# A change to a kernel

A Trainium2 kernel in raw Bass. Each change is traced through the code before it is run; then its result is given, and at the end why.

## The inputs

From the reference program:

~~~python
kernel_name = 'mk_gnn_preln_d1_gnn_r8_fca230'
_drawn_inputs = setup_inputs
def setup_inputs(seed: int=0):
    np.random.seed(seed)
    _w = jnp.asarray
    def _rec_inputs():
        import jax
        import jax.numpy as jnp
        _gk = jax.random.key(seed)
        x = -0.000202 + 1 * jax.random.normal(jax.random.fold_in(_gk, 1), (6250, 64), jnp.float32)
        _s = jax.random.randint(jax.random.fold_in(_gk, 2), (100000,), 0, 6250, jnp.int32)
        _d = jax.random.randint(jax.random.fold_in(_gk, 3), (100000,), 0, 6250, jnp.int32)
        _loop = jnp.arange(6250, dtype=jnp.int32)
        src = jnp.concatenate([_s, _d, _loop])
        dst = jnp.concatenate([_d, _s, _loop])
        _o = jnp.argsort(dst, stable=True)
        src = src[_o]
        dst = dst[_o]
        edge_attr_64 = -5.16925e-05 + 1.00005 * jax.random.normal(jax.random.fold_in(_gk, 11), (206250, 64), jnp.float32)
        return (x, src, dst, edge_attr_64)
    x, src, dst, edge_attr_64 = _rec_inputs()
    def _L0_gnn_setup():
        import jax, jax.numpy as jnp
        import numpy as np
        N_NODES = 12500
        N_EDGES = 200000
        D = 64
        key = jax.random.key(seed)
        ks = jax.random.split(key, 7)
        x = jax.random.normal(ks[0], (N_NODES, D), dtype=jnp.float32)
        edge_index = jax.random.randint(ks[1], (2, N_EDGES), 0, N_NODES, dtype=jnp.int64)
        edge_attr = jax.random.normal(ks[2], (N_EDGES, D), dtype=jnp.float32)
        s = 1.0 / np.sqrt(D)
        W1 = jax.random.normal(ks[3], (D, D), dtype=jnp.float32) * s
        b1 = jnp.zeros((D,), dtype=jnp.float32)
        W2 = jax.random.normal(ks[4], (D, D), dtype=jnp.float32) * s
        b2 = jnp.zeros((D,), dtype=jnp.float32)
        return {'x': x, 'edge_index': edge_index, 'edge_attr': edge_attr, 'W1': W1, 'b1': b1, 'W2': W2, 'b2': b2}
    _L0_gnn_all = _L0_gnn_setup()
    _L0_gnn_in = {k: v for k, v in _L0_gnn_all.items() if k in ('W1', 'b1', 'W2', 'b2')}
    del _L0_gnn_all
    return {'x': x, 'src': src, 'dst': dst, 'edge_attr_64': edge_attr_64, 'L0_gnn_W1': _L0_gnn_in['W1'], 'L0_gnn_b1': _L0_gnn_in['b1'], 'L0_gnn_W2': _L0_gnn_in['W2'], 'L0_gnn_b2': _L0_gnn_in['b2']}
def setup_inputs(seed=0):
    import zlib
    import numpy as np
    out = dict(_drawn_inputs(seed))
    spreads = {'L0_gnn_b1': (0.0, 0.8), 'L0_gnn_b2': (0.0, 0.8)}
    factors = {}
    for name, (base, spread) in spreads.items():
        noise = np.random.default_rng([zlib.crc32(name.encode()), seed]).standard_normal(out[name].shape)
        drawn = base * np.exp(spread * noise) if base else spread * noise
        out[name] = jnp.asarray(drawn.astype(out[name].dtype))
    for name, factor in factors.items():
        out[name] = (out[name] * factor).astype(out[name].dtype)
    return out
~~~

## The kernel

This version passes the check below. Parts that the changes do not touch are left out, as marked.

~~~python
from contextlib import ExitStack
import numpy as np
import concourse.bass as bass
from concourse import mybir
from concourse.alu_op_type import AluOpType as ALU
ACT = mybir.ActivationFunctionType
F32 = mybir.dt.float32
I32 = mybir.dt.int32
AX_X = mybir.AxisListType.X
P = 128
D = 64
EPS = 1e-5
N_NODES = 6250
N_EDGES = 206250
NODES_PER_PART = -(-N_NODES // P)
NODES_PAD = NODES_PER_PART * P
GROUP = 7
N_GROUPS = NODES_PER_PART // GROUP
assert N_GROUPS * GROUP == NODES_PER_PART
TILES_PER_CHUNK = 13
CHUNK = TILES_PER_CHUNK * P
N_CHUNKS = -(-N_EDGES // CHUNK)
EDGES_PAD = N_CHUNKS * CHUNK
SLOTS = 4
PAIR = 2
PAIRS = SLOTS // PAIR
TURNS = N_CHUNKS // SLOTS
assert TURNS * SLOTS == N_CHUNKS
MARGIN = 8
WIN = 64
AGG_COLS = MARGIN + NODES_PAD + WIN
BLOCK = 64
ENDS = 2
SEGMENT_STEPS = 3
N_BLOCKS = NODES_PAD // BLOCK
BANK = 512
TURN_ROWS = (4, GROUP - 4)
TURNS_BESIDE = ((0, 1, 2, 3), (4, 5), (6,), ())
FIRST_HALF = 4
NEAR_CHUNKS, FAR_CHUNKS = slice(0, 3 * SLOTS), slice(3 * SLOTS, N_CHUNKS)
PART = 192
FIRST_PART_TURN = 2
LOOP_PARTS = TURNS - FIRST_PART_TURN
LOOP_NODES = LOOP_PARTS * PART
LAST_NODES = 6048
END_PARTS = ((LOOP_NODES, LAST_NODES), (LAST_NODES, NODES_PAD))
END_COLS = NODES_PAD - LOOP_NODES
PENULT, LAST = LOOP_PARTS, LOOP_PARTS + 1
N_PARTS = LOOP_PARTS + len(END_PARTS)
LAST_CHUNK = -(-LAST_NODES * N_EDGES // (N_NODES * CHUNK)) + 1
assert LOOP_NODES < LAST_NODES and N_CHUNKS - SLOTS < LAST_CHUNK < N_CHUNKS
WEIGHT_LOADS = 6
PE_TILES = (4, 4, 4, 4)
PE_FIRST = (4, 4, 4, 4)
PE_MAX = max(PE_TILES)
PE_TURN = sum(PE_TILES)
CHUNKS_FREE = 2
CANDS_FREE = CHUNKS_FREE * PE_TILES[0]
assert PE_FIRST[-1] == PE_TILES[-1] and PE_MAX >= max(PE_FIRST)
CAND = GROUP
ROW_SLOT = 3
ROW_CHUNKS = [(t, ROW_SLOT) for t in (8, 15, 22, 29)]
ROWS_AT = 11
ROWS_A_LOAD = 4
KEY_BLOCKS = N_GROUPS
KEYS_BEHIND = 1
POOL_LOW = 3
WARM_ROWS = (P, P - 1, P // 2)
FIRST_NEAR = 1
NEAR_GROUPS = sum(len(g) for g in TURNS_BESIDE[:FIRST_NEAR + 1])
CAND_BANKS = 4
F16 = mybir.dt.float16
BF16 = mybir.dt.bfloat16
SCALE = 2048.0
assert D ** 0.5 * SCALE < 65504
ROUND = 1.5 * 2.0 ** 23
def pe_tiles(t, u):
    return PE_FIRST[u] if t == 0 else PE_TILES[u]
def row_tiles(t, u):
    return int((t, u) in ROW_CHUNKS)
def pool_tiles(t, u):
    return TILES_PER_CHUNK - pe_tiles(t, u) - row_tiles(t, u)
def pe_before(t, u, i=0):
    return sum(pe_tiles(c // SLOTS, c % SLOTS) for c in range(t * SLOTS + u)) + i
def pool_through(t, u):
    return sum(pool_tiles(k, u) for k in range(t + 1))
def rows_through(t, u):
    return P * (ROW_CHUNKS.index((t, u)) + 1)
def cand_bank(t, u, i):
    return pe_before(t, u, i) % CAND_BANKS
def bank_uses_before(t, u, i):
    before = pe_before(t, u, i)
    return before - CAND_BANKS + 1 if before >= CAND_BANKS else None
def row_share(t, h):
    turns = [-1] + [turn for turn, _ in ROW_CHUNKS]
    k = sum(turn < t for turn in turns)
    if k == len(turns) or t < turns[k - 1] + 2:
        return 0, range(0)
    place = 2 * (t - turns[k - 1] - 2) + h
    return k - 1, range(min(P, place * ROWS_AT), min(P, (place + 1) * ROWS_AT))
def build(nc, x_rows, x_t, src_t, src_rows, src_keys, src_cands, dst_t, base_t, edges_t, w1, b1, w2, b2, out):
    h_table = nc.dram_tensor("h_table", [NODES_PAD, D], F32, kind="Internal").ap()
    h_store = h_table.rearrange("(a p b) d -> p a (b d)", a=N_GROUPS, p=P)
    key_table = nc.dram_tensor("key_table", [P, P * PE_MAX], F16, kind="Internal").ap()
    with ExitStack() as ctx:
        def sb(name, shape, dt=F32):
            return ctx.enter_context(nc.sbuf_tensor(name, shape, dt))
        def sem(name):
            return ctx.enter_context(nc.semaphore(name))
        xh = sb("xh", [P, 2 * NODES_PER_PART, D])
        x_a = xh[:, 0:NODES_PER_PART, :]
        h_a = xh[:, NODES_PER_PART:, :]
        edge_sum = x_a.rearrange("p j d -> p (j d)")[:, 0:TILES_PER_CHUNK * D].rearrange("p (r d) -> p r d", d=D)
        x_sq = sb("x_sq", [P, NODES_PER_PART, D])
        part_x = sb("part_x", [D, PART])
        part_z1 = sb("part_z1", [D, PART])
        part_out = sb("part_out", [D, PART])
        end_x = sb("end_x", [D, END_COLS])
# ... lines 119 to 138 left out
        ones_col = sb("ones_col", [P, 1])
        dst_i = sb("dst_i", [P, N_CHUNKS, TILES_PER_CHUNK], I32)
        base_i = sb("base_i", [P, N_CHUNKS], I32)
        base_f = sb("base_f", [P, N_CHUNKS])
        side = sb("side", [P, N_CHUNKS, ENDS, TILES_PER_CHUNK])
        offset = sb("offset", [P, N_CHUNKS, ENDS])
        place = sb("place", [P, N_CHUNKS, ENDS])
        place_max = sb("place_max", [P, 1])
        place_min = sb("place_min", [P, 1])
        side_min = sb("side_min", [P, 1])
        low = sb("low", [P, 1])
        apart = sb("apart", [P, 1])
        outside = sb("outside", [P, 1])
        outside_i = sb("outside_i", [1, 1], I32)
        idx_all = sb("idx_all", [P, N_CHUNKS, TILES_PER_CHUNK], I32)
        idx_again = sb("idx_again", [P, TILES_PER_CHUNK], I32)
        edge_pair = [sb(f"edge_pair{h}", [P, PAIR, TILES_PER_CHUNK, D]) for h in range(PAIRS)]
        edge = [edge_pair[u // PAIR][:, u % PAIR, :, :] for u in range(SLOTS)]
        gath_wide = [sb(f"gath{u}", [P, TILES_PER_CHUNK + (u == ROW_SLOT), D]) for u in range(SLOTS)]
        gath = [gath_wide[u][:, 0:TILES_PER_CHUNK, :] for u in range(SLOTS)]
        row_idx = sb("row_idx", [len(ROW_CHUNKS), P], I32)
        parts = sb("parts", [P, ENDS, D, TILES_PER_CHUNK])
        msg = parts[:, 0, :, :].rearrange("p d r -> p (d r)").rearrange("p (r d) -> p r d", d=D)
        ends = [sb(f"ends{u}", [P, ENDS, D]) for u in range(SLOTS)]
        onehot = [sb(f"onehot{u}", [P, ENDS, WIN]) for u in range(SLOTS)]
        src_k = sb("src_k", [P, P * PE_MAX], I32)
        key_h = sb("key_h", [P, P * PE_MAX], F16)
        row_pick = sb("row_pick", [P, PAIR, P], F16)
        src_c = sb("src_c", [P, N_CHUNKS, PE_MAX], I32)
        warm = sb("warm", [P, len(WARM_ROWS), D])
        cand_mask = sb("cand_mask", [P, N_CHUNKS * PE_MAX, CAND])
        key_iota_i = sb("key_iota_i", [P, KEY_BLOCKS], I32)
        key_iota = sb("key_iota", [P, KEY_BLOCKS])
        key_bias = sb("key_bias", [P, KEY_BLOCKS])
        hot_bias = sb("hot_bias", [P, 1])
        table_hi = sb("table_hi", [P, KEY_BLOCKS, D, CAND], F16)
        table_lo = sb("table_lo", [P, KEY_BLOCKS, D, CAND], F16)
        key_pair = [sb(f"key_pair{h}", [P, PAIR, P * PE_MAX], F16) for h in range(PAIRS)]
        key = [key_pair[u // PAIR][:, u % PAIR, :] for u in range(SLOTS)]
        keyhot = [sb(f"keyhot{i}", [P, KEY_BLOCKS, P * PE_MAX], F16) for i in range(2)]
# ... lines 179 to 195 left out
        ps_edge = ctx.enter_context(nc.psum_tensor("ps_edge", [P, 2 * BANK], F32))
        ps = [ctx.enter_context(nc.psum_tensor(f"ps{i}", [P, BANK], F32)) for i in range(2)] + \
            [ps_edge[:, i * BANK:(i + 1) * BANK] for i in range(2)]
        edge_near = ps_edge[:, 0:TILES_PER_CHUNK * D].rearrange("p (r d) -> p r d", d=D)
        ps_cand = [ctx.enter_context(nc.psum_tensor(f"ps_cand{i}", [P, BANK], F32)) for i in range(CAND_BANKS)]
# ... lines 201 to 224 left out
        outside_counted = sem("outside_counted")
        flag_ready = sem("flag_ready")
        keys_made = sem("keys_made")
        keys_stored = sem("keys_stored")
        key_step = sem("key_step")
        row_picked = sem("row_picked")
        masks_made = sem("masks_made")
        keys_spread = sem("keys_spread")
        table_hi_made = sem("table_hi_made")
        table_made = sem("table_made")
        key_loaded = [sem(f"key_loaded{h}") for h in range(PAIRS)]
        keyhot_ready = sem("keyhot_ready")
        cands_ready = sem("cands_ready")
        masked = sem("masked")
        selected = sem("selected")
        first_idx_loaded = sem("first_idx_loaded")
        late_idx_loaded = sem("late_idx_loaded")
        row_idx_loaded = sem("row_idx_loaded")
        rows_landed = sem("rows_landed")
        edge_loaded = [sem(f"edge_loaded{h}") for h in range(PAIRS)]
        gathered = [sem(f"gathered{u}") for u in range(SLOTS)]
        slot_taken = sem("slot_taken")
        summed = sem("summed")
        edge_copied = sem("edge_copied")
        parted = sem("parted")
        ends_ready = sem("ends_ready")
        key_bias_made = sem("key_bias_made")
        key_distances = sem("key_distances")
        act_hots = sem("act_hots")
        scattered = sem("scattered")
        accumulated = sem("accumulated")
        warmed = sem("warmed")
        g_free = sem("g_free")
        g_idx_loaded = sem("g_idx_loaded")
        g_edge_loaded = sem("g_edge_loaded")
        g_gathered = sem("g_gathered")
        g_summed = sem("g_summed")
        g_msg = sem("g_msg")
        g_begun = sem("g_begun")
        g_onehot = sem("g_onehot")
        g_scattered = sem("g_scattered")
        g_step = sem("g_step")
        g_accumulated = sem("g_accumulated")
        layer1_done = sem("layer1_done")
        z1_ready = sem("z1_ready")
        layer2_done = sem("layer2_done")
        out_ready = sem("out_ready")
        out_stored = sem("out_stored")
        again_loaded = sem("again_loaded")
        again_layer1 = sem("again_layer1")
        again_z1 = sem("again_z1")
        again_layer2 = sem("again_layer2")
        again_out = sem("again_out")
        again_stored = sem("again_stored")
        def slot_rows(t, u):
            shift = int(u == ROW_SLOT and not row_tiles(t, u))
            return gath_wide[u][:, shift:shift + TILES_PER_CHUNK, :]
        def gather_rows(rows, idx, tiles, signal, released=None):
            for r in range(tiles):
                if released is not None and r in released:
                    nc.gpsimd.wait_ge(cands_ready, released[r])
                nc.gpsimd.indirect_dma_start(
                    out=rows[:, r, :], out_offset=None, in_=h_table,
                    in_offset=bass.IndirectOffsetOnAxis(ap=idx[:, r:r + 1], axis=0),
                ).then_inc(signal, 16)
        def first(t):
            return isinstance(t, int) and t == 0
        def back(t, u, n):
            turns = (n - u + SLOTS - 1) // SLOTS
            return t - turns, u - n + turns * SLOTS
        def near(t, u):
            return u > 0 or not first(t)
        def iota_grid(n):
            return iota_f[:, 0:n].unsqueeze(1).to_broadcast([P, TILES_PER_CHUNK, n])
        def alone(t, u):
            return isinstance(t, int) and (t, u) == (TURNS - 1, SLOTS - 1)
        def scatter_window(t, u):
            return ps[1][:, 0:WIN] if alone(t, u) else ps[0][:, u % PAIR * WIN:(u % PAIR + 1) * WIN]
        def scatter_ends(u, bank, signal):
            for k in range(ENDS):
                last = nc.tensor.matmul(bank[k * D:(k + 1) * D, :], ends[u][:, k, :], onehot[u][:, k, :],
                                        start=True, stop=True)
            last.then_inc(signal, 1)
        def scatter_strays(bank, signal):
            for r in range(TILES_PER_CHUNK):
                half = slice(r % 2 * D, r % 2 * D + D)
                last = nc.tensor.matmul(bank[half, 0:BLOCK], msg[:, r, :], stray_hot[:, r, :], start=(r < 2),
                                        stop=(r >= TILES_PER_CHUNK - 2))
            last.then_inc(signal, 1)
        def turn_bank(g, k):
            return g % 2 * len(TURN_ROWS) + k
        def centre(engine, g):
            return engine.tensor_tensor(x_a[:, group_rows(g), :], x_a[:, group_rows(g), :],
                                        row_mean[:, group_rows(g)].unsqueeze(2).to_broadcast([P, GROUP, D]),
                                        ALU.subtract)
        def group_rows(g):
            return slice(g * GROUP, (g + 1) * GROUP)
        def first_layer(nodes, n, out, done):
            nc.tensor.matmul(out, w1_sb[:, :], agg[:, bass.ds(nodes + MARGIN, n)], start=True,
                             stop=True).then_inc(done, 1)
        def first_relu(out, bank, ready):
            nc.scalar.activation(out, bank, ACT.Relu, bias=b1_sb[:, 0:1]).then_inc(ready, 1)
        def second_layer(z1, out, done):
            nc.tensor.matmul(out, w2_sb[:, :], z1, start=True, stop=True).then_inc(done, 1)
        def add_residual(out, x, bank, ready):
            nc.vector.scalar_tensor_tensor(out=out, in0=bank, scalar=b2_sb[:, 0:1], in1=x, op0=ALU.add,
                                           op1=ALU.add).then_inc(ready, 1)
        part_bank = [ps[1][0:D, k * PART:(k + 1) * PART] for k in range(2)]
        def end_cols(part):
            start, stop = END_PARTS[part - LOOP_PARTS]
            return slice(start - LOOP_NODES, stop - LOOP_NODES)
        def end_bank(part, layer):
            start, stop = END_PARTS[part - LOOP_PARTS]
            return ps_cand[2 * (part - LOOP_PARTS) + layer][0:D, 0:stop - start]
        def first_end_layer(part, done):
            first_layer(END_PARTS[part - LOOP_PARTS][0], END_PARTS[part - LOOP_PARTS][1] - END_PARTS[part - LOOP_PARTS][0],
                        end_bank(part, 0), done)
        block = ctx.enter_context(nc.Block())
        @block.sync
        def _(sp):
            for g in range(1, N_GROUPS, 2):
                sp.dma_start(x_a[:, group_rows(g), :], x_rows[:, g, :, :]).then_inc(x_loaded[g], 16)
            sp.dma_start(src_k[:, :], src_keys).then_inc(keys_loaded, 16)
            sp.dma_start(idx_all[:, 0:SLOTS, :], src_t[:, 0:SLOTS, :]).then_inc(first_idx_loaded, 16)
            for h in range(PAIRS):
                sp.dma_start(edge_pair[h][:, :, :, :], edges_t[:, h * PAIR:(h + 1) * PAIR, :, :]
                             ).then_inc(edge_loaded[h], 16)
            for g in range(N_GROUPS):
                sp.wait_ge(h_ready, g + 1)
                sp.dma_start(h_store[:, g, :], h_a[:, group_rows(g), :].rearrange("p b d -> p (b d)")
                             ).then_inc(h_stored, 16)
            sp.wait_ge(keys_made, 1)
            sp.dma_start(key_table, key_h[:, :]).then_inc(keys_stored, 16)
            sp.wait_ge(keys_stored, 16)
            for h in range(1, PAIRS):
                sp.dma_start(key_pair[h][:, :, :].rearrange("p c e -> p (c e)"),
                             key_table[h * PAIR:(h + 1) * PAIR].rearrange("c e -> (c e)").partition_broadcast(P)
                             ).then_inc(key_loaded[h], 16)
            def fetch_rows(k, rows):
                for p in range(rows.start, rows.stop, ROWS_A_LOAD):
                    n = min(ROWS_A_LOAD, rows.stop - p)
                    _, nodes = nc.values_load_multi_w_load_instructions(
                        row_idx[k:k + 1, p:p + n], engines=(mybir.EngineType.SP,), min_val=0, max_val=NODES_PAD - 1,
                        skip_runtime_bounds_check_because="the sources are node numbers")
                    for i, node in enumerate(nodes):
                        sp.dma_start(gath_wide[ROW_SLOT][p + i:p + i + 1, 0, :], h_table[bass.ds(node, 1), :]
                                     ).then_inc(rows_landed, 16)
            def load_pair(t, h):
                rows = bass.ds(t * SLOTS + h * PAIR, PAIR)
                end = (h + 1) * PAIR
                if (t, h) == (1, 0):
                    sp.wait_ge(keyhot_ready, 1)
                sp.wait_ge(act_hots, t * SLOTS + (end - SLOTS))
                sp.dma_start(key_pair[h][:, :, :].rearrange("p c e -> p (c e)"),
                             key_table[rows].rearrange("c e -> (c e)").partition_broadcast(P)
                             ).then_inc(key_loaded[h], 16)
                fetch_rows(*row_share(t, h))
                sp.wait_ge(summed, t * SLOTS + end)
                sp.dma_start(edge_pair[h][:, :, :, :], edges_t[:, rows, :, :]).then_inc(edge_loaded[h], 16)
            sp.dma_start(idx_all[:, SLOTS:, :], src_t[:, SLOTS:, :]).then_inc(late_idx_loaded, 16)
            sp.dma_start(row_idx[:, :], src_rows).then_inc(row_idx_loaded, 16)
            sp.dma_start(b1_sb[:, :], b1).then_inc(weights_loaded, 16)
            for half in range(2):
                sp.dma_start(w1_sb[half * D:(half + 1) * D, :], w1).then_inc(weights_loaded, 16)
            sp.dma_start(w2_sb[:, :], w2).then_inc(weights_loaded, 16)
            sp.dma_start(b2_sb[:, :], b2).then_inc(weights_loaded, 16)
            sp.dma_start(end_x[:, :], x_t[:, LOOP_NODES:]).then_inc(weights_loaded, 16)
            sp.wait_ge(row_idx_loaded, 16)
            sp.wait_ge(h_stored, 16 * N_GROUPS)
            for t in range(1, FIRST_PART_TURN + 1):
                for h in range(PAIRS):
                    load_pair(t, h)
            sp.dma_start(part_x[:, :], x_t[:, 0:PART]).then_inc(part_loaded, 16)
            for t in range(FIRST_PART_TURN + 1, TURNS):
                for h in range(PAIRS):
                    load_pair(t, h)
                sp.wait_ge(out_ready, t - FIRST_PART_TURN)
                sp.dma_start(out[:, bass.ds(t * PART - (FIRST_PART_TURN + 1) * PART, PART)], part_out[:, :]
                             ).then_inc(out_stored, 16)
                sp.wait_ge(out_stored, t * 16 - 16 * FIRST_PART_TURN)
                sp.dma_start(part_x[:, :], x_t[:, bass.ds(t * PART - FIRST_PART_TURN * PART, PART)]
                             ).then_inc(part_loaded, 16)
            def store_end(part, ready, count, stored):
                sp.wait_ge(ready, count)
                sp.dma_start(out[:, END_PARTS[part - LOOP_PARTS][0]:END_PARTS[part - LOOP_PARTS][1]],
                             end_out[:, end_cols(part)]).then_inc(stored, 16)
            sp.wait_ge(out_ready, LOOP_PARTS)
            sp.dma_start(out[:, LOOP_NODES - PART:LOOP_NODES], part_out[:, :]).then_inc(out_stored, 16)
            store_end(PENULT, out_ready, PENULT + 1, out_stored)
            sp.wait_ge(flag_ready, 1)
            flag = sp.value_load(outside_i[0:1, 0:1], min_val=0, max_val=P)
            with sp.If(flag > 0):
                with sp.Fori(0, N_CHUNKS) as c:
                    sp.wait_ge(g_free, c + 1)
                    sp.dma_start(idx_again[:, :].rearrange("p (c r) -> p c r", c=1), src_t[:, bass.ds(c, 1), :]
                                 ).then_inc(g_idx_loaded, 16)
                    sp.dma_start(edge_pair[0][:, 0:1, :, :], edges_t[:, bass.ds(c, 1), :, :]).then_inc(g_edge_loaded, 16)
                sp.wait_ge(out_stored, 16 * LAST)
                with sp.Fori(0, LOOP_PARTS) as k:
                    sp.dma_start(part_x[:, :], x_t[:, bass.ds(k * PART, PART)]).then_inc(again_loaded, 16)
                    sp.wait_ge(again_out, k + 1)
                    sp.sem_inc(store_begun, 1)
                    sp.dma_start(out[:, bass.ds(k * PART, PART)], part_out[:, :]).then_inc(again_stored, 16)
                    sp.wait_ge(again_stored, k * 16 + 16)
                    sp.sem_inc(store_begun, 1)
# ... lines 430 to 434 left out
        def _(pool):
# ... lines 436 to 438 left out
            part_ends = part_ends_i[:, :].rearrange("p (t u) -> p t u", u=SLOTS)
            nc.gpsimd.iota(part_ends[:, :, 0:1], [[PART, TURNS], [0, 1]], base=-PART, channel_multiplier=0
                           ).then_inc(part_ends_made, 1)
            nc.gpsimd.iota(part_ends[:, :, 1:SLOTS], [[PART, TURNS], [0, SLOTS - 1]], base=0, channel_multiplier=0
                           ).then_inc(part_ends_made, 1)
            for g in range(N_GROUPS):
# ... lines 445 to 454 left out
            for i, n in enumerate(WARM_ROWS):
                nc.gpsimd.indirect_dma_start(
                    out=warm[0:n, i, :], out_offset=None, in_=x_rows.rearrange("p a b d -> (p a b) d"),
                    in_offset=bass.IndirectOffsetOnAxis(ap=iota_p[0:n, 0:1], axis=0),
                ).then_inc(warmed, 16)
            pool.wait_ge(first_idx_loaded, 16)
            pool.wait_ge(h_stored, 16 * N_GROUPS)
            def gather_chunk(t, u):
                if (t, u) == (1, 0):
                    pool.wait_ge(late_idx_loaded, 16)
                pool.wait_ge(summed, t * SLOTS + (u + 1))
                n, m, k = pool_tiles(t, u), pe_tiles(t, u), row_tiles(t, u)
                gather_rows(slot_rows(t, u)[:, k:, :], idx_all[:, t * SLOTS + u, k:], n, gathered[u],
                            {i * n // m: pe_before(t, u, i) + 1 for i in range(m)})
            pool.sem_inc(summed, SLOTS)
            pool.sem_inc(cands_ready, CANDS_FREE)
            for t in range(TURNS):
                for u in range(SLOTS):
                    gather_chunk(t, u)
            pool.wait_ge(warmed, 16 * len(WARM_ROWS))
            pool.wait_ge(flag_ready, 1)
            flag = pool.value_load(outside_i[0:1, 0:1], min_val=0, max_val=P)
            with pool.If(flag > 0):
                with pool.Fori(0, N_CHUNKS) as c:
                    pool.wait_ge(g_free, c + 1)
                    pool.wait_ge(g_idx_loaded, c * 16 + 16)
                    pool.sem_inc(slot_taken, 1)
                    gather_rows(gath[0], idx_again, TILES_PER_CHUNK, g_gathered)
        @block.scalar
        def _(act):
# ... lines 485 to 491 left out
            def mean(g):
                act.wait_ge(dve_sums, g + 1)
                nc.scalar.activation(row_mean[:, group_rows(g)], row_sum[:, group_rows(g)], ACT.Copy,
                                     scale=1.0 / D).then_inc(mean_ready, 1)
            def square(g):
                act.wait_ge(centred, g + 1)
                nc.scalar.activation(x_sq[:, group_rows(g), :], x_a[:, group_rows(g), :], ACT.Square
                                     ).then_inc(squared, 1)
            def deviation(groups):
                j = slice(groups[0] * GROUP, (groups[-1] + 1) * GROUP)
                act.wait_ge(summed_sq, groups[-1] + 1)
                nc.scalar.activation(row_std[:, j], row_ssq[:, j], ACT.Sqrt, bias=eps_col[:, 0:1],
                                     scale=1.0 / D).then_inc(std_ready, 1)
# ... lines 505 to 512 left out
            def spread_keys():
                for u in range(PAIR):
                    act.wait_ge(keys_spread, u + 1)
                    nc.scalar.activation(key[u], ps_cand[CAND_BANKS - 1 - u][:, 0:P * PE_MAX], ACT.Copy
                                         ).then_inc(key_loaded[0], 16 // PAIR)
# ... lines 518 to 523 left out
            def zero_odd_half():
                act.wait_ge(ident_made, 1)
                nc.scalar.activation(agg[D:2 * D, :], iota_f[D:2 * D, 0:1].to_broadcast([D, AGG_COLS]), ACT.Copy,
                                     scale=0.0).then_inc(odd_half_zeroed, 1)
            agg_rows = agg[0:D, MARGIN:MARGIN + NODES_PAD].rearrange("d (a p b) -> d a b p", a=N_GROUPS, b=GROUP)
            def copy_turned(g):
                for k, n in enumerate(TURN_ROWS):
                    b = sum(TURN_ROWS[:k])
                    act.wait_ge(turned, g * len(TURN_ROWS) + k + 1)
                    nc.scalar.activation(agg_rows[:, g, b:b + n, :],
                                         ps[turn_bank(g, k)][0:D, 0:n * P].rearrange("d (b p) -> d b p", p=P),
                                         ACT.Copy).then_inc(turned_copied, 1)
            def copy_edges(t, u):
                if u % PAIR == 0 or first(t):
                    act.wait_ge(edge_loaded[u // PAIR], t * 16 + 16)
                nc.scalar.activation(edge_near, edge[u], ACT.Copy).then_inc(edge_copied, 1)
            def key_differences(t, u):
                n = pe_tiles(t, u) * P
                if u % PAIR == 0 or first(t):
                    act.wait_ge(key_loaded[u // PAIR], t * 16 + 16)
                if u >= 2 or not first(t):
                    act.wait_ge(cands_ready, pe_before(*back(t, u, 1)) + CANDS_FREE)
                for a in range(KEY_BLOCKS):
                    last = nc.scalar.activation(keyhot[u % 2][:, a, 0:n], key[u][:, P * PE_MAX - n:], ACT.Abs,
                                                bias=key_bias[:, a:a + 1])
                last.then_inc(key_distances, 1)
            def key_hots(t, u):
                n = pe_tiles(t, u) * P
                act.wait_ge(key_distances, t * SLOTS + u)
                nc.scalar.activation(keyhot[u % 2][:, :, 0:n], keyhot[u % 2][:, :, 0:n], ACT.Relu,
                                     bias=hot_bias[:, 0:1], scale=-1.0 / SCALE).then_inc(act_hots, 1)
            def compare_keys(t, u):
                key_differences(t, u)
                key_hots(t, u)
            def copy_next(t, u):
                act.wait_ge(parted, t * SLOTS + u)
                copy_edges(t, u)
            act.sem_inc(act_hots, 1)
            act.wait_ge(key_bias_made, 1)
            for u in range(SLOTS - 1):
# ... lines 564 to 566 left out
                if u == FIRST_NEAR:
                    act.wait_ge(turned_copied, NEAR_GROUPS * len(TURN_ROWS))
                    copy_edges(0, 1)
            copy_next(0, 2)
# ... lines 571 to 576 left out
            for t in range(FIRST_PART_TURN, TURNS):
                for u in range(SLOTS):
                    if u == SLOTS - 1:
                        act.wait_ge(layer1_done, t - (FIRST_PART_TURN - 1))
                        first_relu(part_z1[:, :], part_bank[0], z1_ready)
                    copy_next(*back(t, u, 2))
# ... lines 583 to 601 left out
        def _(dve):
            steps = [0]
            def then(ins):
                steps[0] += 1
                ins.then_inc(dve_step, 1)
                dve.wait_ge(dve_step, steps[0])
# ... lines 608 to 621 left out
            def quotient(out, steps_of, n):
                then(nc.vector.tensor_scalar(steps_of[0], n, 1.0 / CAND, -(CAND // 2) / CAND, ALU.mult, ALU.add))
                then(nc.vector.tensor_scalar(steps_of[1], steps_of[0], ROUND, None, ALU.add))
                return nc.vector.tensor_scalar(out, steps_of[1], -ROUND, None, ALU.add)
            def compare_first_keys():
                dve.wait_ge(key_loaded[0], 16)
                for a in range(KEY_BLOCKS):
                    last = nc.vector.tensor_scalar(keyhot[0][:, a, :], key[0], key_iota[:, a:a + 1], 1.0 / SCALE,
                                                   ALU.is_equal, ALU.mult)
                last.then_inc(keyhot_ready, 1)
# ... lines 632 to 635 left out
            def square_sums(g):
                dve.wait_ge(squared, g + 1)
                nc.vector.tensor_reduce(row_ssq[:, group_rows(g)], x_sq[:, group_rows(g), :], AX_X,
                                        ALU.add).then_inc(summed_sq, 1)
            def inverse(half, groups):
                j = slice(groups[0] * GROUP, (groups[-1] + 1) * GROUP)
                dve.wait_ge(std_ready, half + 1)
                then(nc.vector.reciprocal(row_rstd[:, j], row_std[:, j]))
            def scaled(g):
                nc.vector.scalar_tensor_tensor(
                    out=h_a[:, group_rows(g), :], in0=x_a[:, group_rows(g), :], scalar=0.0,
                    in1=row_rstd[:, group_rows(g)].unsqueeze(2).to_broadcast([P, GROUP, D]),
                    op0=ALU.max, op1=ALU.mult).then_inc(h_ready, 1)
# ... lines 649 to 667 left out
            def candidate_masks(t):
                n = SLOTS * PE_MAX
                return nc.vector.tensor_tensor(cand_mask[:, bass.ds(t * n, n), :],
                                               cand[:, bass.ds(t * SLOTS, SLOTS), :].rearrange("p c r -> p (c r)").unsqueeze(2)
                                               .to_broadcast([P, n, CAND]),
                                               iota_f[:, 0:CAND].unsqueeze(1).to_broadcast([P, n, CAND]),
                                               ALU.is_equal).then_inc(masks_made, 1)
            def candidate_numbers():
                then(nc.vector.tensor_copy(src_cf[:, :, :], src_c[:, :, :]))
                then(quotient(quot_c0[:, :, :], (quot_c0[:, :, :], quot_c1[:, :, :]), src_cf[:, :, :]))
                then(nc.vector.scalar_tensor_tensor(out=cand[:, :, :], in0=quot_c0[:, :, :], scalar=-float(CAND),
                                                    in1=src_cf[:, :, :], op0=ALU.mult, op1=ALU.add))
            def sides(chunks, k):
                r = k * (TILES_PER_CHUNK - 1)
                then(nc.vector.tensor_tensor(side[:, chunks, k, :], dst_i[:, chunks, :], dst_i[:, chunks, r:r + 1]
                                             .to_broadcast([P, chunks.stop - chunks.start, TILES_PER_CHUNK]),
                                             ALU.is_equal))
            def window_places(chunks):
                then(nc.vector.tensor_tensor(offset[:, chunks, :], dst_i[:, chunks, 0:TILES_PER_CHUNK:TILES_PER_CHUNK - 1],
                                             base_i[:, chunks].unsqueeze(2)
                                             .to_broadcast([P, chunks.stop - chunks.start, ENDS]), ALU.subtract))
                nc.vector.tensor_copy(place[:, chunks, 0], offset[:, chunks, 0])
                then(nc.vector.scalar_tensor_tensor(out=place[:, chunks, 1], in0=side[:, chunks, 0, TILES_PER_CHUNK - 1],
                                                    scalar=0.5, in1=offset[:, chunks, 1], op0=ALU.mult, op1=ALU.add))
            def covered_edges():
                then(nc.vector.tensor_tensor(stray[:, :, :], side[:, :, 0, :], side[:, :, 1, :], ALU.max))
            def least_covered():
                then(nc.vector.tensor_reduce(side_min[:, :], stray[:, :, :], mybir.AxisListType.XY, ALU.min))
            def outside_edges():
                then(nc.vector.tensor_reduce(place_max[:, :], place[:, :, :], mybir.AxisListType.XY, ALU.max))
                then(nc.vector.tensor_reduce(place_min[:, :], place[:, :, :], mybir.AxisListType.XY, ALU.min))
                then(nc.vector.tensor_copy(base_f[:, :], base_i[:, :]))
                dve.wait_ge(part_ends_made, 2)
                then(nc.vector.tensor_tensor(room[:, :], base_i[:, :], part_ends_i[:, :], ALU.subtract))
                then(nc.vector.tensor_reduce(least_room[:, :], room[:, :], AX_X, ALU.min))
                then(nc.vector.tensor_reduce(last_base[:, :], base_f[:, LAST_CHUNK:], AX_X, ALU.min))
                then(nc.vector.tensor_scalar(low[:, :], place_min[:, :], 0.0, None, ALU.is_lt))
                then(nc.vector.scalar_tensor_tensor(out=apart[:, :], in0=side_min[:, :], scalar=1.0,
# ... lines 706 to 714 left out
            def combine(t, u, between=None, ready=None):
                c = t * SLOTS + u
                if u > 0 or not first(t):
                    dve.wait_ge(selected, pe_before(t, u))
                if u == 0:
                    dve.wait_ge(masks_made, t + 1)
                for i in range(pe_tiles(t, u)):
                    buf = cand_bank(t, u, i)
                    mask = cand_mask[:, bass.ds(c * PE_MAX + (PE_MAX - pe_tiles(t, u) + i), 1), :]
                    dve.wait_ge(cands_ready, pe_before(t, u, i) + (1 + CANDS_FREE))
                    nc.vector.tensor_tensor(picked[i][:, :, :],
                                            ps_cand[buf][:, 0:D * CAND].rearrange("p (d b) -> p d b", b=CAND),
                                            mask.to_broadcast([P, D, CAND]), ALU.mult).then_inc(masked, 1)
                    if ready is not None:
                        segment_step(i, *ready)
                    dve.wait_ge(masked, pe_before(t, u, i) + 1)
                    nc.vector.tensor_reduce(slot_rows(t, u)[:, TILES_PER_CHUNK - pe_tiles(t, u) + i, :], picked[i][:, :, :], AX_X,
                                            ALU.add).then_inc(selected, 1)
                if between is not None:
                    dve.wait_ge(layer2_done, between - (FIRST_PART_TURN - 1))
                    dve.wait_ge(part_loaded, between * 16 - 16 * (FIRST_PART_TURN - 1))
                    add_residual(part_out[:, :], part_x[:, :], part_bank[1], out_ready)
                if ready is not None:
                    for step in range(pe_tiles(t, u), SEGMENT_STEPS):
                        segment_step(step, *ready)
                if u % 2 and not first(t):
                    dve.wait_ge(scattered, c - SLOTS + 1)
                nc.vector.tensor_tensor(onehot[u][:, :, :], iota_f[:, 0:WIN].unsqueeze(1).to_broadcast([P, ENDS, WIN]),
                                        place[:, bass.ds(c, 1), :].rearrange("p c k -> p (c k)").unsqueeze(2)
                                        .to_broadcast([P, ENDS, WIN]),
                                        ALU.is_equal)
            def sum_edges(t, u):
                if near(t, u):
                    dve.wait_ge(edge_copied, t * SLOTS + u)
                else:
                    dve.wait_ge(edge_loaded[u // PAIR], t * 16 + 16)
                dve.wait_ge(gathered[u], 16 * pool_through(t, u))
                if row_tiles(t, u):
                    dve.wait_ge(rows_landed, 16 * rows_through(t, u))
                if alone(t, u):
                    dve.wait_ge(selected, pe_before(t, u, pe_tiles(t, u)))
                nc.vector.tensor_tensor(edge_near if near(t, u) else edge_sum, slot_rows(t, u),
                                        edge_near if near(t, u) else edge[u], ALU.add).then_inc(summed, 1)
            def part_edges(t, u):
                dve.wait_ge(summed, t * SLOTS + (u + 1 + SLOTS))
                for k in range(ENDS):
                    last = nc.vector.scalar_tensor_tensor(
                        out=parts[:, k, :, :], in0=(edge_near if near(t, u) else edge_sum).rearrange("p r d -> p d r"),
                        scalar=0.0,
                        in1=side[:, bass.ds(t * SLOTS + u, 1), k, :].rearrange("p c r -> p (c r)").unsqueeze(1)
                        .to_broadcast([P, D, TILES_PER_CHUNK]), op0=ALU.max, op1=ALU.mult)
                last.then_inc(parted, 1)
            def add_parts(t, u):
                dve.wait_ge(parted, t * SLOTS + u + 1)
                nc.vector.tensor_reduce(ends[u][:, :, :], parts[:, :, :, :], AX_X, ALU.add).then_inc(ends_ready, 1)
            def segment_step(step, t, u):
                if step == 0:
                    sum_edges(t, u)
                elif step == 1:
                    part_edges(t, u)
                elif step == 2:
                    add_parts(t, u)
            def window_base(t, u):
                return dve.value_load(base_i[0:1, bass.ds(t * SLOTS + u, 1)], min_val=0, max_val=N_NODES - 1)
            def accumulate(t, u, base=None, scattered_through=0, behind=False):
                if base is None:
                    base = window_base(t, u)
                dve.wait_ge(scattered, t * SLOTS + (u + 1 + scattered_through))
                if u % PAIR == 0 or not behind:
                    dve.wait_ge(accumulated, t * SLOTS + u + 1)
                window = bass.ds(base + MARGIN, WIN)
                nc.vector.tensor_tensor(agg[:, window], agg[:, window],
                                        scatter_window(t, u), ALU.add).then_inc(accumulated, 1)
            def chunk(t, u, since=2, between=None, late=(6, 5)):
                if u == 0:
                    candidate_masks(t)
                if u % 2:
                    for n in late:
                        accumulate(*back(t, u, n), scattered_through=n - late[-1], behind=True)
                if since >= 1:
                    combine(*back(t, u, 1), between, back(t, u, 2) if since >= 2 else None)
            dve.wait_ge(meta_loaded, 16 * 3)
            candidate_numbers()
# ... lines 798 to 805 left out
            nc.vector.memset(agg[0:D, 0:MARGIN], 0.0)
            dve.wait_ge(turned_copied, N_GROUPS * len(TURN_ROWS))
            nc.vector.memset(agg[0:D, MARGIN + NODES_PAD:], 0.0).then_inc(accumulated, 1)
            for u in range(SLOTS):
                chunk(1, u, late=(5,) if u == 1 else (6, 5))
                if u < ENDS:
                    sides(FAR_CHUNKS, u)
# ... lines 813 to 817 left out
            dve.wait_ge(weights_loaded, 16 * WEIGHT_LOADS)
            base_before = window_base(TURNS - 2, SLOTS - 1)
            bases = [window_base(TURNS - 1, u) for u in range(SLOTS)]
            for t in range(FIRST_PART_TURN, TURNS):
                for u in range(SLOTS):
                    chunk(t, u, between=t if u == SLOTS - 1 else None)
            combine(TURNS - 1, SLOTS - 1, None, (TURNS - 1, SLOTS - 2))
            accumulate(TURNS - 2, SLOTS - 1, base_before, 1)
            accumulate(TURNS - 1, 0, bases[0])
            for step in range(SEGMENT_STEPS):
                if step == SEGMENT_STEPS - 1:
                    dve.wait_ge(outside_counted, 1)
                    nc.vector.tensor_copy(outside_i[0:1, 0:1], ps_cand[3][0:1, BANK - 1:BANK]).then_inc(flag_ready, 1)
                segment_step(step, TURNS - 1, SLOTS - 1)
            accumulate(TURNS - 1, 1, bases[1], 1)
            accumulate(TURNS - 1, 2, bases[2])
# ... lines 834 to 839 left out
            with dve.If(flag > 0):
                dve.wait_ge(out_stored, 16 * LAST)
                nc.vector.tensor_scalar(offset[:, :, :], place[:, :, :], 0.0, None, ALU.is_ge).then_inc(g_step, 1)
                dve.wait_ge(g_step, 1)
                nc.vector.scalar_tensor_tensor(out=offset[:, :, :], in0=place[:, :, :], scalar=float(WIN),
# ... lines 845 to 858 left out
                with dve.Fori(0, N_CHUNKS) as c:
                    nc.vector.tensor_copy(stray_rel[:, :],
                                          stray[:, bass.ds(c, 1), :].rearrange("p c r -> p (c r)")).then_inc(g_step, 1)
                    dve.wait_ge(g_edge_loaded, c * 16 + 16)
                    dve.wait_ge(g_gathered, c * (16 * TILES_PER_CHUNK) + 16 * TILES_PER_CHUNK)
# ... lines 864 to 889 left out
        def _(pe):
            def turn_h(g):
                pe.wait_ge(ident_made, 1)
                pe.wait_ge(h_ready, g + 1)
                for k, n in enumerate(TURN_ROWS):
                    if g >= 2:
                        pe.wait_ge(turned_copied, (g - 2) * len(TURN_ROWS) + k + 1)
                    for i in range(n):
                        last = nc.tensor.transpose(ps[turn_bank(g, k)][0:D, i * P:(i + 1) * P],
                                                   h_a[:, g * GROUP + sum(TURN_ROWS[:k]) + i, :], ident[:, :])
                    last.then_inc(turned, 1)
# ... lines 901 to 928 left out
            def scatter_chunk(t, u):
                c = t * SLOTS + u
                if u % PAIR and not alone(t, u):
                    pe.wait_ge(accumulated, c + 1)
                pe.wait_ge(ends_ready, c + 1)
                scatter_ends(u, scatter_window(t, u), scattered)
# ... lines 935 to 938 left out
            for u in range(PAIR):
                nc.tensor.matmul(ps_cand[CAND_BANKS - 1 - u][:, 0:P * PE_MAX], row_pick[:, u, :], key_h[:, :],
                                 start=True, stop=True).then_inc(keys_spread, 1)
            first_candidates()
            for g in TURNS_BESIDE[0][2:]:
                turn_h(g)
            for u in range(1, SLOTS):
                candidates(0, u)
                for g in TURNS_BESIDE[u]:
                    turn_h(g)
            pe.wait_ge(turned_copied, N_GROUPS * len(TURN_ROWS))
            scatter_chunk(0, 0)
            def pair(t, u, layer):
                candidates(t, u)
                if layer and u >= PAIR:
                    pe.wait_ge(z1_ready, t - (FIRST_PART_TURN - 1))
                    second_layer(part_z1[:, :], part_bank[1], layer2_done)
                candidates(t, u + 1)
                scatter_chunk(*back(t, u, 3))
                scatter_chunk(*back(t, u, 2))
                if layer and u < PAIR:
                    first_layer(t * PART - FIRST_PART_TURN * PART, PART, part_bank[0], layer1_done)
# ... lines 961 to 968 left out
            pe.wait_ge(outside_ready, 1)
            pe.wait_ge(masked, pe_before(TURNS, 0))
            nc.tensor.matmul(ps_cand[3][0:1, BANK - 1:BANK], outside[:, :], ones_col[:, :], start=True,
                             stop=True).then_inc(outside_counted, 1)
            pe.wait_ge(accumulated, 1 + LAST_CHUNK)
            first_end_layer(PENULT, layer1_done)
# ... lines 975 to 1002 left out
def kernel(x, src, dst, edge_attr_64, L0_gnn_W1, L0_gnn_b1, L0_gnn_W2, L0_gnn_b2):
# ... lines 1004 to 1015 left out
    edges = np.full((EDGES_PAD, D), -1e30, np.float32)
# ... lines 1017 to 1034 left out
    args = [nc.dram_tensor(name, a.shape, mybir.dt.from_np(a.dtype), kind="ExternalInput").ap()
            for name, a in arrays.items()]
    args.append(nc.dram_tensor("out", [D, NODES_PAD], F32, kind="ExternalOutput").ap())
# ... lines 1038 to 1041 left out
~~~

## The check

Each version is built for the chip and then run in the instruction-level simulator with its race detector on. The run must end, and the outputs must be finite and agree with the reference within bounds. A version can fail by a data race, a semaphore race, a deadlock, NaN or inf, wrong values, a read of memory that it has not written, or a refusal by the build. The simulator fills memory that was never written with NaN and refuses most reads of bytes that still belong to an earlier tile.

## Change 1, to the kernel above

~~~diff
--- before.py
+++ after.py
@@ -58,10 +58,11 @@
 CANDS_FREE = CHUNKS_FREE * PE_TILES[0]
 assert PE_FIRST[-1] == PE_TILES[-1] and PE_MAX >= max(PE_FIRST)
 CAND = GROUP
-ROW_SLOT = 3
-ROW_CHUNKS = [(t, ROW_SLOT) for t in (8, 15, 22, 29)]
-ROWS_AT = 11
+ROW_SLOTS = (3, 1)
+ROWS_AT = (16, 6)
 ROWS_A_LOAD = 4
+ROW_TILES = (TURNS - 1) * PAIRS * sum(ROWS_AT) // P
+ROW_CHUNKS = [((-(-P * (k + 1) // sum(ROWS_AT)) - 1) // PAIRS + 1, ROW_SLOTS[k % 2]) for k in range(ROW_TILES)]
 KEY_BLOCKS = N_GROUPS
 KEYS_BEHIND = 1
 POOL_LOW = 3
@@ -85,19 +86,15 @@
 def pool_through(t, u):
     return sum(pool_tiles(k, u) for k in range(t + 1))
 def rows_through(t, u):
-    return P * (ROW_CHUNKS.index((t, u)) + 1)
+    return P * (ROW_CHUNKS.index((t, u)) // 2 + 1)
 def cand_bank(t, u, i):
     return pe_before(t, u, i) % CAND_BANKS
 def bank_uses_before(t, u, i):
     before = pe_before(t, u, i)
     return before - CAND_BANKS + 1 if before >= CAND_BANKS else None
-def row_share(t, h):
-    turns = [-1] + [turn for turn, _ in ROW_CHUNKS]
-    k = sum(turn < t for turn in turns)
-    if k == len(turns) or t < turns[k - 1] + 2:
-        return 0, range(0)
-    place = 2 * (t - turns[k - 1] - 2) + h
-    return k - 1, range(min(P, place * ROWS_AT), min(P, (place + 1) * ROWS_AT))
+def row_share(t, h, edges):
+    begin = ((t - 1) * PAIRS + h) * sum(ROWS_AT) + (ROWS_AT[0] if edges else 0)
+    return range(begin, min(begin + ROWS_AT[edges], P * ROW_TILES))
 def build(nc, x_rows, x_t, src_t, src_rows, src_keys, src_cands, dst_t, base_t, edges_t, w1, b1, w2, b2, out):
     h_table = nc.dram_tensor("h_table", [NODES_PAD, D], F32, kind="Internal").ap()
     h_store = h_table.rearrange("(a p b) d -> p a (b d)", a=N_GROUPS, p=P)
@@ -154,7 +151,7 @@
         idx_again = sb("idx_again", [P, TILES_PER_CHUNK], I32)
         edge_pair = [sb(f"edge_pair{h}", [P, PAIR, TILES_PER_CHUNK, D]) for h in range(PAIRS)]
         edge = [edge_pair[u // PAIR][:, u % PAIR, :, :] for u in range(SLOTS)]
-        gath_wide = [sb(f"gath{u}", [P, TILES_PER_CHUNK + (u == ROW_SLOT), D]) for u in range(SLOTS)]
+        gath_wide = [sb(f"gath{u}", [P, TILES_PER_CHUNK + (u in ROW_SLOTS), D]) for u in range(SLOTS)]
         gath = [gath_wide[u][:, 0:TILES_PER_CHUNK, :] for u in range(SLOTS)]
         row_idx = sb("row_idx", [len(ROW_CHUNKS), P], I32)
         parts = sb("parts", [P, ENDS, D, TILES_PER_CHUNK])
@@ -240,7 +237,7 @@
         first_idx_loaded = sem("first_idx_loaded")
         late_idx_loaded = sem("late_idx_loaded")
         row_idx_loaded = sem("row_idx_loaded")
-        rows_landed = sem("rows_landed")
+        rows_landed = [sem(f"rows_landed{s}") for s in ROW_SLOTS]
         edge_loaded = [sem(f"edge_loaded{h}") for h in range(PAIRS)]
         gathered = [sem(f"gathered{u}") for u in range(SLOTS)]
         slot_taken = sem("slot_taken")
@@ -277,7 +274,7 @@
         again_out = sem("again_out")
         again_stored = sem("again_stored")
         def slot_rows(t, u):
-            shift = int(u == ROW_SLOT and not row_tiles(t, u))
+            shift = int(u in ROW_SLOTS and not row_tiles(t, u))
             return gath_wide[u][:, shift:shift + TILES_PER_CHUNK, :]
         def gather_rows(rows, idx, tiles, signal, released=None):
             for r in range(tiles):
@@ -360,15 +357,17 @@
                 sp.dma_start(key_pair[h][:, :, :].rearrange("p c e -> p (c e)"),
                              key_table[h * PAIR:(h + 1) * PAIR].rearrange("c e -> (c e)").partition_broadcast(P)
                              ).then_inc(key_loaded[h], 16)
-            def fetch_rows(k, rows):
-                for p in range(rows.start, rows.stop, ROWS_A_LOAD):
-                    n = min(ROWS_A_LOAD, rows.stop - p)
+            def fetch_rows(rows):
+                while len(rows):
+                    k, p = rows.start // P, rows.start % P
+                    n = min(ROWS_A_LOAD, len(rows), P - p)
                     _, nodes = nc.values_load_multi_w_load_instructions(
                         row_idx[k:k + 1, p:p + n], engines=(mybir.EngineType.SP,), min_val=0, max_val=NODES_PAD - 1,
                         skip_runtime_bounds_check_because="the sources are node numbers")
                     for i, node in enumerate(nodes):
-                        sp.dma_start(gath_wide[ROW_SLOT][p + i:p + i + 1, 0, :], h_table[bass.ds(node, 1), :]
-                                     ).then_inc(rows_landed, 16)
+                        sp.dma_start(gath_wide[ROW_CHUNKS[k][1]][p + i:p + i + 1, 0, :], h_table[bass.ds(node, 1), :]
+                                     ).then_inc(rows_landed[k % 2], 16)
+                    rows = rows[n:]
             def load_pair(t, h):
                 rows = bass.ds(t * SLOTS + h * PAIR, PAIR)
                 end = (h + 1) * PAIR
@@ -378,9 +377,11 @@
                 sp.dma_start(key_pair[h][:, :, :].rearrange("p c e -> p (c e)"),
                              key_table[rows].rearrange("c e -> (c e)").partition_broadcast(P)
                              ).then_inc(key_loaded[h], 16)
-                fetch_rows(*row_share(t, h))
+                fetch_rows(row_share(t, h, False))
                 sp.wait_ge(summed, t * SLOTS + end)
                 sp.dma_start(edge_pair[h][:, :, :, :], edges_t[:, rows, :, :]).then_inc(edge_loaded[h], 16)
+                if h == 0 or t <= FIRST_PART_TURN:
+                    fetch_rows(row_share(t, h, True))
             sp.dma_start(idx_all[:, SLOTS:, :], src_t[:, SLOTS:, :]).then_inc(late_idx_loaded, 16)
             sp.dma_start(row_idx[:, :], src_rows).then_inc(row_idx_loaded, 16)
             sp.dma_start(b1_sb[:, :], b1).then_inc(weights_loaded, 16)
@@ -401,6 +402,7 @@
                 sp.wait_ge(out_ready, t - FIRST_PART_TURN)
                 sp.dma_start(out[:, bass.ds(t * PART - (FIRST_PART_TURN + 1) * PART, PART)], part_out[:, :]
                              ).then_inc(out_stored, 16)
+                fetch_rows(row_share(t, PAIRS - 1, True))
                 sp.wait_ge(out_stored, t * 16 - 16 * FIRST_PART_TURN)
                 sp.dma_start(part_x[:, :], x_t[:, bass.ds(t * PART - FIRST_PART_TURN * PART, PART)]
                              ).then_inc(part_loaded, 16)
@@ -750,7 +752,7 @@
                     dve.wait_ge(edge_loaded[u // PAIR], t * 16 + 16)
                 dve.wait_ge(gathered[u], 16 * pool_through(t, u))
                 if row_tiles(t, u):
-                    dve.wait_ge(rows_landed, 16 * rows_through(t, u))
+                    dve.wait_ge(rows_landed[ROW_SLOTS.index(u)], 16 * rows_through(t, u))
                 if alone(t, u):
                     dve.wait_ge(selected, pe_before(t, u, pe_tiles(t, u)))
                 nc.vector.tensor_tensor(edge_near if near(t, u) else edge_sum, slot_rows(t, u),
~~~

### Trace

1. The hunks in order.
- Constants: `ROW_SLOT` and four listed chunks become `ROW_SLOTS = (3, 1)`, `ROWS_AT = (16, 6)`, and computed `ROW_TILES` and `ROW_CHUNKS`.
- `rows_through` divides the index by 2; `row_share` returns a global row range from `(t, h, edges)`.
- `gath_wide` for slot 1 gains a 14th column; `row_idx` gets `len(ROW_CHUNKS)` partitions.
- `rows_landed` becomes two semaphores.
- `slot_rows` shifts by one in slots 1 and 3.
- `fetch_rows` walks global rows and splits them at tile edges.
- `load_pair` fetches before the `summed` wait and again after the edge load; the SP loop fetches between the out store and its wait.
- `sum_edges` waits on the semaphore of its slot.

2. Constants by hand. `N_CHUNKS` = ceil(206250/1664) = 124, so `TURNS` = 31. `ROW_TILES` = 30·2·22 // 128 = 1320 // 128 = 10. Calling (t−1)·2+h a place, tile k ends at place ceil(128(k+1)/22)−1: 5, 11, 17, 23, 29, 34, 40, 46, 52, 58. The turns are place//2+1, giving (3,3), (6,1), (9,3), (12,1), (15,3), (18,1), (21,3), (24,1), (27,3), (30,1). None is chunk (30,3), the `alone` one.

3. Does the row order have gaps or overlaps? Place j covers 22j to 22j+21: first 16, then 6. For t = 1 and 2, both parts of both h run inside `load_pair` through `if h == 0 or t <= FIRST_PART_TURN`. For t ≥ 3, h=0 runs there, and h=1's six rows run in the SP loop with `row_share(t, PAIRS - 1, True)`. Each part runs once, in ascending order. Place 58 starts at 1276 and is cut to 1276..1279. Later ranges, such as `range(1292, 1280)`, have length 0, so `while len(rows)` skips them. All 1280 rows are fetched.

4. Splitting at tile edges: place 5's late part is 126..131. The first trip has k=0, p=126 and n=min(4,6,2)=2; the next has k=1, p=0, n=4. Part starts and 128 are even, so n is 2 or 4. The operand `row_idx[k:k + 1, p:p + n]` stays in one partition, k ≤ 9, inside [10, 128]. Slicing a range gives a range, and `ROWS_AT[edges]` indexes by a boolean, which Python allows.

5. Who writes `row_idx` and `h_table` first? `sp.wait_ge(row_idx_loaded, 16)` and `sp.wait_ge(h_stored, 16 * N_GROUPS)` stand before the t=1 loop, so every fetch follows both. The lines of `kernel` that build `src_rows` are left out; nothing printed contradicts ten rows there.

6. Which tile feeds which semaphore? `rows_landed[k % 2]`: even k is slot 3, and `ROW_SLOTS.index(3)` = 0; odd k is slot 1, index 1. For (3,3) the wait is 16·128·1 = 2048; for (6,1) index 1//2 = 0 gives 2048 on the other semaphore; for (30,1) 9//2+1 = 5 gives 10240, from tiles 1, 3, 5, 7, 9. Totals and targets match.

7. Could increments of tile k+2 meet the wait for tile k, with many DMAs sharing one semaphore? The Trainium skill's DMA page warns that two DMAs in flight on one semaphore can fill each other's count. Tile 2 starts at row 256, in place 11, (6,1), whose first part is 242..257. Before it, SP passed (6,0)'s `sp.wait_ge(summed, 26)`. `summed` begins with Pool's 4, so 22 chunks are summed, through chunk 21, and tile 0's sum is chunk 15. Tile 3 starts at row 384 in place 17, after (9,0)'s wait for 38−4 = 34 sums; tile 1's is chunk 25. Tile 9 starts at row 1152 in place 52, after (26,1)'s 104 sums; tile 7's is chunk 97. Spacing is about 5.8 places throughout, so the wait for tile k has passed before any increment for k+2. Within a tile only the full total is waited for. The race closes on the `summed` wait.

8. Overwrite of column 0: only row chunks use it, since other chunks in slots 1 and 3 take columns 1..13 through `shift`. The last reader is `sum_edges` of tile k, whose `.then_inc(summed, 1)` is the increment counted in step 7. Before tile 1 nobody reads slot 1's column 0, so no uninitialised value is reached.

9. Slot 1's other columns. In a row chunk Pool has 13−4−1 = 8 tiles, in columns 1..8, and VectorE writes 9..12. In a plain chunk Pool has nine, columns 1..9, and VectorE writes 10..13. Column 9 changes writer. Going in: VectorE writes it in `combine(6,1)`, after its own `sum_edges(5,1)` waited for `gathered[1]`; `part_edges(5,1)` then waits on `summed`, so the read is complete. Coming out: Pool's gather for (7,1) waits `summed` ≥ 30, i.e. 26 sums including chunk 25 = (6,1). Both directions are ordered. First use: chunk (0,1) fills 1..13 completely.

10. Pool's release map with n=8, m=4 is {0,2,4,6}: four distinct keys. Both `gathered[u]` and `pool_through` use `pool_tiles`, so the counts agree, now with five row chunks in each of slots 1 and 3. `idx_all[:, c, 1:]` skips edge tile 0, which the row fetch supplies.

11. Deadlock: does a sum need a fetch that SP issues behind something later? Chunk (6,1) needs row 255, in the first part of (6,1)'s load. SP gets there after (6,0)'s wait for 22 sums, then `act_hots` ≥ 24. The initial increment stands for chunk 0, so that means hots through chunk 23; ScalarE makes those before it needs sum 25. For (18,1), row 767 lies in (18,0)'s late part (764..769), after 74−4 = 70 sums; it is needed at chunk 73. For (30,1), row 1279 comes before (30,0)'s sum wait.

12. The tightest late case is (3,3): rows 126 and 127 come after SP's t=3 `sp.wait_ge(out_ready, 1)`. VectorE makes that in `chunk(2, 3)`, through `combine(2,2)` with `between=2`, which needs `part_loaded` 16 from before the loop. `sum_edges(3,3)` runs in `chunk(4, 1)`. SP also passed (3,1)'s wait for 12 sums. VectorE's `chunk(3, 3)` wants `part_loaded` 32, which SP issues after these fetches; they wait on nothing themselves. The chain advances.

13. The moved fetch between the store and `out_stored` touches only `gath_wide`, `row_idx` and `h_table`; `part_x` is still refilled behind `out_ready` and `out_stored`. In `sum_edges`, slot 3 and slot 1 row chunks are the only ones with `row_tiles` 1, so `ROW_SLOTS.index(u)` never raises.

14. Legality and space: each fetch is one 256-byte row, DRAM to one SBUF partition, issued from SP with an increment of 16, the form already used. Slot 1 grows by 256 bytes per partition; `row_idx` stays 512 bytes wide. The allocation total cannot be formed because declarations are left out. One semaphore is added, and the skill gives 256 per core. No printed line still names `ROW_SLOT`.

15. Weighing: no count disagrees, and no access is left unordered. The riskiest new access is the write of tile k+2's first rows into column 0 while tile k's sum could still read it; `sp.wait_ge(summed, t * SLOTS + end)` of an earlier pair closes it. What remains is the unseen space total and the left-out host lines for `src_rows`. The forecast is that the version passes.

Verdict before the run: it passes the check (chance of passing: 86 in 100).

### Result

The version passed the check.

## Why change 1 passed

A near version failed with a semaphore race:

~~~text
SemaphoreRace: DVE (I-16511) waits for semaphore $149 rows_landed >= 2048, which can be met by SP (I-103) (incremented it to 16), SP (I-108) (incremented it to 32), SP (I-113) (incremented it to 48), SP (I-118) (incremented it to 64), SP (I-132) (incremented it to 80), SP (I-137) (incremented it to 96), SP (I-142) (incremented it to 112), SP (I-147) (incremented it to 128), SP (I-161) (incremented it to 144), SP (I-166) (incremented it to 160), SP (I-171) (incremented it to 176), SP (I-176) (incremented it to 192), SP (I-190) (incremented it to 208), SP (I-195) (incremented it to 224), SP (I-200) (incremented it to 240), SP (I-205) (incremented it to 256), SP (I-221) (incremented it to 272), [cut]
~~~

From that version to this one:

~~~diff
--- before.py
+++ after.py
@@ -87,5 +87,5 @@
     return sum(pool_tiles(k, u) for k in range(t + 1))
 def rows_through(t, u):
-    return P * (ROW_CHUNKS.index((t, u)) + 1)
+    return P * (ROW_CHUNKS.index((t, u)) // 2 + 1)
 def cand_bank(t, u, i):
     return pe_before(t, u, i) % CAND_BANKS
@@ -238,5 +238,5 @@
         late_idx_loaded = sem("late_idx_loaded")
         row_idx_loaded = sem("row_idx_loaded")
-        rows_landed = sem("rows_landed")
+        rows_landed = [sem(f"rows_landed{s}") for s in ROW_SLOTS]
         edge_loaded = [sem(f"edge_loaded{h}") for h in range(PAIRS)]
         gathered = [sem(f"gathered{u}") for u in range(SLOTS)]
@@ -367,5 +367,5 @@
                     for i, node in enumerate(nodes):
                         sp.dma_start(gath_wide[ROW_CHUNKS[k][1]][p + i:p + i + 1, 0, :], h_table[bass.ds(node, 1), :]
-                                     ).then_inc(rows_landed, 16)
+                                     ).then_inc(rows_landed[k % 2], 16)
                     rows = rows[n:]
             def load_pair(t, h):
@@ -753,5 +753,5 @@
                 dve.wait_ge(gathered[u], 16 * pool_through(t, u))
                 if row_tiles(t, u):
-                    dve.wait_ge(rows_landed, 16 * rows_through(t, u))
+                    dve.wait_ge(rows_landed[ROW_SLOTS.index(u)], 16 * rows_through(t, u))
                 if alone(t, u):
                     dve.wait_ge(selected, pe_before(t, u, pe_tiles(t, u)))
~~~

The risk is the completion count of the fetched rows. `row_share` runs on across tile edges: the late part of place 5 is rows 126..131, so `fetch_rows` issues rows 126 and 127 of tile 0 and at once 128..131 of tile 1. Nothing makes SP wait for chunk (3,3)'s sum in between.

In the near version all rows raised one `rows_landed`. The message reports DVE's `rows_landed >= 2048` as a wait that several SP increments can meet. Its list is cut, so the named surplus is likely tile 1's rows: the count could reach 2048 with a tile 0 row still in flight. The DMA page states the same rule: two DMAs in flight on one semaphore can fill each other's count.

The four differing hunks repair this. `rows_landed[k % 2]` sends neighbouring tiles to different semaphores, `ROW_SLOTS.index(u)` picks the matching one, and `// 2 + 1` recounts the target. Tiles k and k+2 still share one. There `sp.wait_ge(summed, t * SLOTS + end)` holds: before row 256, SP has passed 26 in (6,0), and less Pool's 4 that is 22 sums, through chunk 21, while tile 0 is summed as chunk 15.

The old kernel shared one semaphore safely because its `row_share` started the next tile two turns after a row chunk.

The trace in hindsight. Step 7 decided it: it asks whether another tile's increments can meet a wait, and closes the k and k+2 case on the `summed` wait. Its counts recompute: 22 sums against chunk 15, 34 against 25, 104 against 97. Step 6 supplies the matching targets, 2048 to 10240. It does not spell out that adjacent tiles k and k+1 overlap in flight, which is the near version's fault; the pairing in step 6 covers it. Step 5 (`src_rows`) and step 14 (the space total) rested on left-out lines; the pass settles both for this build and simulator run. The chip was not run.

To carry over. When DMA fetches for successive tiles run back to back, check that no later tile's increment on the same semaphore can be issued before the earlier tile's wait has passed or the increments that it counts have all arrived. Alternating two semaphores needs that ordering proved only for tiles k and k+2.
